# A change to a kernel

A Trainium2 kernel in raw Bass. Each change is traced through the code before it is run; then its result is given, and at the end why.

## The inputs

From the reference program:

~~~python
kernel_name = 'mk_conv_preact_d2_conv_nchw384_r2_940166'
~~~

The reference program's inputs, by name, type and shape:

~~~text
x: float32 [32, 192, 56, 56]
L0_conv_weight: float32 [192, 1, 31, 31]
L0_conv_bias_term: float32 [192]
L1_conv_weight_coord: float32 [1, 4, 2]
L1_conv_radius: float32 [1, 4, 1, 1]
L1_conv_weights: float32 [1, 192, 4]
~~~

## The kernel

This version passes the check below. Parts that the changes do not touch are left out, as marked.

~~~python
from contextlib import ExitStack
import concourse.bass as bass
from concourse import mybir
ALU = mybir.AluOpType
ACT = mybir.ActivationFunctionType
AX_X = mybir.AxisListType.X
F32 = mybir.dt.float32
F32R = mybir.dt.float32r
P = 128
B, C, H, W = 32, 192, 56, 56
GROUPS = 32
CG = C // GROUPS
BANDS = 4
HB = 16
HB_LAST = H - (BANDS - 1) * HB
RUN = HB * W
HALF = RUN // 2
HALVES = H * W // HALF
M = 2 * H
JW = W // 2
N = JW * B
BANK = 512
JH = JW // 2
# ... lines 24 to 46 stand in the diff
SECOND_SLOTS = [s for s in range(SLOTS) if PATTERN[s][0] == SECOND]
LATE_SLOTS = [s for s in SECOND_SLOTS if PATTERN[s][1] >= CG - 2]
NORM_STEPS = 22
class Filter:
    def __init__(self, K, first_pair):
        self.K = K
        self.pad = K // 2
        self.first_pair = first_pair
        self.offset = -1 - 2 * first_pair
        self.d0 = -((self.pad + self.offset + 1) // 2)
# ... lines 57 to 63 stand in the diff
        self.windows = []
        for q in range(BANDS):
            first, last = HB * q, min(H, HB * q + HB) - 1
# ... lines 67 to 69 left out
        self.padded = self.L * self.period + self.margin * self.cell
    def taps(self, parity_in, parity_out):
        rest = parity_in - parity_out + self.offset + self.pad
# ... lines 73 to 87 stand in the diff
        return list(range(SLOTS))
    return [s for s in range(SLOTS) if 0 <= channel(i, s)[1] < GROUPS]
def channel(i, s):
    conv, c = PATTERN[s]
    return conv, (i if conv == FIRST else i - 2 if s in LATE_SLOTS else i - 1), c
def job(i, s):
    if isinstance(i, int) and not 2 <= i < GROUPS:
        return sum(len(slots(k)) for k in range(i)) + slots(i).index(s)
# ... lines 96 to 101 stand in the diff
    while at >= len(here):
        at -= len(here)
        i = i + 1
# ... lines 105 to 108 left out
def earlier(i, s):
    here = slots(i)
    if s != here[0]:
        return i, here[here.index(s) - 1]
# ... lines 113 to 119 stand in the diff
def on_gpsimd(i):
    return not isinstance(i, int) or i >= 2
def norm2_group(i, s):
# ... lines 123 to 133 left out
def norm2_ordinal(i):
    return 2 * GROUPS - 1 if isinstance(i, int) and i == GROUPS - 1 else i * 2 + 2
def positive(value):
    return not isinstance(value, int) or value > 0
def conv_norm_kernel(nc, x, weight1, bias, coord, radius, weight2, out):
    f1, f2 = Filter(K1, -1), Filter(K2, 0)
    with ExitStack() as ctx:
        def sb(name, shape, dt=F32):
            return ctx.enter_context(nc.sbuf_tensor(name, shape, dt))
        def sem(name):
            return ctx.enter_context(nc.semaphore(name))
# ... lines 145 to 152 stand in the diff
        toep2 = sb("toep2", [P, T_RING, f2.block], F32R)
        bias_all = sb("bias_all", [P, C])
        part1 = sb("part1", [P, 2, CG, 6])
        part2 = sb("part2", [P, 2, CG, 6])
        norm1 = sb("norm1", [P, 2])
        norm2 = sb("norm2", [P, 2])
        agg = sb("agg", [P, 2, 2])
        halves = sb("halves", [B, 2, HALVES])
# ... lines 161 to 180 stand in the diff
        x_landed = sem("x_landed")
        w_landed = sem("w_landed")
        w_later_landed = sem("w_later_landed")
        bias_landed = sem("bias_landed")
        params_landed = sem("params_landed")
        toep1_landed = [sem(f"toep1_landed{k}") for k in range(T_RING)]
        toep2_landed = [sem(f"toep2_landed{k}") for k in range(T_RING)]
        bufs_zeroed = sem("bufs_zeroed")
        area2_zeroed = sem("area2_zeroed")
        area1_zeroed = sem("area1_zeroed")
        sums_ready = sem("sums_ready")
# ... lines 192 to 199 left out
        w_lo_ready = sem("w_lo_ready")
        padded_stored = sem("padded_stored")
        parts1_ready = sem("parts1_ready")
        parts2_ready = sem("parts2_ready")
        norm_chain = sem("norm_chain")
        var_ready = sem("var_ready")
        std_ready = sem("std_ready")
        xn_ready = sem("xn_ready")
        xt_ready = sem("xt_ready")
        xd_ready = sem("xd_ready")
        hi_ready = sem("hi_ready")
# ... lines 211 to 217 stand in the diff
        out_stored = sem("out_stored")
# ... lines 219 to 247 stand in the diff
        def padded_rows(k, u, part):
            f = STAGES[k][0][0]
            rows = padded(k, u)[:, 0:f.L * f.period].rearrange("p (m r o e) -> p e r o m", m=f.L, o=2, e=2)
            return rows[:, part, f.margin:f.margin + f.K, :, :]
        def margins(k, u):
            f = STAGES[k][0][0]
            rows = padded(k, u)[:, 0:f.L * f.period].rearrange("p (m n) -> p m n", m=f.L)
            return rows[:, :, 0:f.margin * f.cell], padded(k, u)[:, f.L * f.period:]
        def untapped(k, u):
            f, _, e = STAGES[k][u]
            places = []
            for o in range(2):
# ... lines 260 to 266 stand in the diff
            return images[:, k, :].rearrange("p (h w) -> p h w", w=WP)
        def xt_view(start, dims):
            return bass.AP(xt, start * B, [[N_T * B, P]] + dims)
        def transposed():
            return xt_view(AT_ODD, [[B, JE], [(AT_EVEN + 1 - AT_ODD) * B, 2], [1, B]])
        def shifted_even():
            return xt_view(AT_EVEN, [[B, 2], [1, N_D]])
        def repeated_odd():
# ... lines 275 to 283 stand in the diff
            return raw[:, g % X_RING, c * RUN:(c + 1) * RUN]
        def band_rows(q):
            return HB if q < BANDS - 1 else HB_LAST
# ... lines 287 to 295 left out
        def _(sp):
# ... lines 297 to 299 left out
            def load_toeplitz(m, place, f, padded, toep, landed):
                for q in range(BANDS):
                    (lo, hi), rows = f.windows[q], band_rows(q)
                    first = HB - rows
                    for e in range(2):
                        src = bass.AP(padded, m * (2 * f.padded) + e * f.padded + (lo - HB * q + f.pad + first) * f.cell,
# ... lines 306 to 308 left out
                        sp.dma_start(slabs[:, :, lo * f.cell:hi * f.cell].bitcast(F32), src).then_inc(landed[place], 16)
# ... lines 310 to 313 left out
            def store(g, c0, c1):
                for q in range(BANDS):
                    sp.dma_start(dram_band(out_dram, g, q, c0, c1), raw_band(g, q, c0, c1)).then_inc(out_stored, 16)
# ... lines 317 to 328 stand in the diff
                    issued[0] += 1
            def filters_stored():
                sp.wait_ge(padded_stored, 16 * issued[0])
            store_filters(0, 0, CG)
            filters_stored()
            sp.wait_ge(toep_zeroed, 1)
# ... lines 335 to 337 left out
            def filters_and_first_loads(k):
                if k == 1:
                    store_filters(0, CP // 2, CP)
# ... lines 341 to 346 stand in the diff
                    filters_stored()
                    sp.wait_ge(toep_zeroed, 2)
# ... lines 349 to 361 stand in the diff
                if not isinstance(m, int) or m < C:
                    (load_toeplitz1 if conv == FIRST else load_toeplitz2)(m, c % T_RING)
            def iteration(i):
                for s in slots(i):
                    n = job(i, s)
                    if positive(n):
                        sp.wait_ge(conv_done, n)
# ... lines 369 to 371 left out
                    if s == 5 and not (isinstance(i, int) and i < 2):
                        sp.wait_ge(residual_added, job(i, 3) + 1)
                        store(i - 2, CG // 2, CG)
                    if s == 7 and not (isinstance(i, int) and (i == 0 or i + 2 >= GROUPS)):
# ... lines 376 to 381 stand in the diff
                        store(i - 1, 0, CG // 2)
            iteration(0)
            iteration(1)
# ... lines 385 to 388 left out
            for c in range(CG // 2, CG):
                sp.wait_ge(residual_added, SLOTS * GROUPS - (CG - 1 - c))
                store(GROUPS - 1, c, c + 1)
            sp.wait_ge(out_stored, 16 * BANDS * (2 * GROUPS + CG // 2 - 1))
        @block.gpsimd
        def _(pool):
# ... lines 395 to 425 left out
            def filters_low(k):
                for u, (f, t, e) in enumerate(STAGES[k]):
                    done = BEFORE[k] + u
# ... lines 429 to 437 stand in the diff
                                            ).then_inc(w_lo_ready, 1)
                    pool.wait_ge(w_hi_ready, 2 * done + 2)
                    nc.gpsimd.tensor_tensor(low[:, :, :, f.D:f.L], work_sums(k, u), high[:, :, :, f.D:f.L], ALU.subtract
                                            ).then_inc(w_lo_ready, 1)
                    pool.wait_ge(w_lo_ready, 2 * (done + 1))
                    if WORKS[k] == 1 and u == 0:
                        for x in untapped(k, 1):
# ... lines 445 to 451 stand in the diff
                nc.gpsimd.memset(cleared[-1], 0.0).then_inc(zeroed, 1)
                pool.wait_ge(zeroed, 1)
            nc.gpsimd.memset(toep1[:].bitcast(F32), 0.0).then_inc(toep_zeroed, 1)
# ... lines 455 to 458 left out
            pool.wait_ge(w_lo_ready, 2 * BEFORE[1])
# ... lines 460 to 465 left out
            pool.wait_ge(padded_stored, 16 * 10)
            clear(2, area1_zeroed)
            filters_low(2)
# ... lines 469 to 477 stand in the diff
            with pool.Fori(2, GROUPS) as i:
                iteration(i)
            iteration(GROUPS)
            iteration(GROUPS + 1)
        @block.scalar
        def _(act):
            def normalise(i, s):
                n = job(i, s)
                conv, g, c = channel(i, s)
                norm = norm1 if conv == FIRST else norm2
                if c == 0:
                    act.wait_ge(norm_chain, (norm_ordinal(conv, g) + 1) * NORM_STEPS)
                if positive(n + 1 - I_RING):
                    act.wait_ge(xt_ready, n + 1 - I_RING)
                nc.scalar.activation(image(ring(i, s, I_RING))[:, :, 1:1 + W], raw_rows(g, c), ACT.Identity,
                                     bias=norm[:, 0:1], scale=norm[:, 1:2]).then_inc(xn_ready, 1)
# ... lines 494 to 514 stand in the diff
            def lay_taps(k, u):
# ... lines 516 to 522 stand in the diff
                    nc.scalar.activation(work(k, u)[:, :, o, first:first + count],
                                         taps[:, ::-1, column:column + 2 * count - 1:2], ACT.Copy).then_inc(taps_laid, 1)
            def high_taps(k, u):
                f, done = STAGES[k][u][0], BEFORE[k] + u
# ... lines 527 to 537 stand in the diff
            act.dma_start(w2_src[:], weight2.rearrange("o (t p) n -> p t (o n)", p=CP)).then_inc(params_landed, 16)
            act.dma_start(coord_all[:], coord.rearrange("o n e -> o (n e)").to_broadcast([CP, POINTS * 2])).then_inc(params_landed, 16)
            act.dma_start(radius_all[:], radius.rearrange("o n a b -> o (n a b)").to_broadcast([CP, POINTS])).then_inc(params_landed, 16)
            act.wait_ge(w_landed, 16)
            act.wait_ge(bufs_zeroed, BUFS_ZEROED)
# ... lines 543 to 555 left out
            def filter_share(n):
# ... lines 557 to 569 left out
                if n == 4:
                    act.wait_ge(area1_zeroed, 1)
                    act.wait_ge(w_later_landed, 16)
                    lay_taps(2, 0)
                    high_taps(2, 0)
# ... lines 575 to 580 stand in the diff
                peeled = isinstance(i, int)
                for s in slots(i):
                    after, then = later(i, s, AHEAD), later(i, s, AHEAD + 1)
                    group2 = norm2_group(i, s)
# ... lines 585 to 596 left out
                        copy_p2(i, s)
                    if peeled and i == 0 and job(i, s) == CG - 1 - AHEAD:
# ... lines 599 to 605 stand in the diff
            with act.Fori(2, GROUPS - 1) as i:
                iteration(i)
            for k in range(GROUPS - 1, GROUPS + 2):
# ... lines 609 to 623 stand in the diff
                link(nc.vector.bn_aggr(agg[0:B * (BANDS - 1), 1, :],
                                       parts[0:B * (BANDS - 1), 1].rearrange("p c k -> p (c k)")))
                settle()
                for q in range(BANDS):
# ... lines 628 to 633 stand in the diff
                link(nc.vector.tensor_scalar(small[:, 6:7], small[:, 0:1], 1.0 / HALVES, None, ALU.mult))
                settle()
# ... lines 636 to 643 left out
                nc.vector.tensor_scalar(small[:, 4:5], small[:, 3:4], 1.0 / HALVES, EPS, ALU.mult, ALU.add).then_inc(var_ready, 1)
# ... lines 645 to 652 left out
                settle()
                link(nc.vector.tensor_tensor(small[:, 7:8], small[:, 7:8], small[:, 0:1], ALU.mult))
# ... lines 655 to 664 stand in the diff
                    nc.vector.bn_stats(parts[0:held, k, c, :], raw_channel(g, c)[0:held, k * HALF:(k + 1) * HALF]
                                       ).then_inc(parts_ready, 1)
            def transpose_in(i, s):
                n = job(i, s)
                dve.wait_ge(xn_ready, n + 1)
                if positive(n):
                    dve.wait_ge(lo_ready, n)
                nc.vector.transpose(transposed(), blocks(image(ring(i, s, I_RING)))[:, :, ::-1, :]).then_inc(xt_ready, 1)
# ... lines 673 to 708 stand in the diff
                    dve.wait_ge(residual_added, job(i, s) + 1)
                    nc.vector.memset(wait_carrier[:], 0.0)
                conv, g, c = channel(i, s)
                statistics(part2, parts2_ready, g, c, halves)
            for u in range(len(STAGES[0])):
                for part in margins(0, u):
# ... lines 715 to 721 stand in the diff
            dve.wait_ge(bufs_zeroed, BUFS_ZEROED)
            nc.vector.memset(acc[B * (BANDS - 1):P], 0.0).then_inc(acc_zeroed, 1)
            def sum_taps(u):
# ... lines 725 to 739 stand in the diff
                dve.wait_ge(x0_landed[k], 16 * BANDS)
                for c in (2 * k, 2 * k + 1):
# ... lines 742 to 757 left out
            def iteration(i):
                peeled = isinstance(i, int)
                for s in slots(i):
                    conv, g, c = channel(i, s)
                    n = job(i, s)
                    after, before = later(i, s, AHEAD), earlier(i, s)
# ... lines 764 to 777 stand in the diff
                        if after and not on_gpsimd(after[0]):
                            differences(*after)
# ... lines 780 to 783 left out
                            statistics2(i, 0)
                        if s in measured and s == min(measured):
# ... lines 786 to 793 stand in the diff
                        outputs(i, s)
                        transpose_out(i, s)
# ... lines 796 to 832 left out
        @block.tensor
        def _(pe):
# ... lines 835 to 857 stand in the diff
                    pe.wait_ge(lo_ready, n + 1)
                    if positive(n + 1 - P_RING):
                        pe.wait_ge(y_ready, n + 1 - P_RING)
                    conv, g, c = channel(i, s)
                    f, toep, landed = (f1, toep1, toep1_landed) if conv == FIRST else (f2, toep2, toep2_landed)
                    pe.wait_ge(landed[c % T_RING], g * (16 * 2 * BANDS * CG // T_RING) + 16 * 2 * BANDS * (c // T_RING + 1))
# ... lines 864 to 885 left out
~~~

## The check

Each version is built for the chip and then run in the instruction-level simulator with its race detector on. The run must end, and the outputs must be finite and agree with the reference within bounds. A version can fail by a data race, a semaphore race, a deadlock, NaN or inf, wrong values, a read of memory that it has not written, or a refusal by the build. The simulator fills memory that was never written with NaN and refuses most reads of bytes that still belong to an earlier tile.

## Change 1, to the kernel above

~~~diff
--- before.py
+++ after.py
@@ -24,23 +24,29 @@
 WP = W + 4
 JE = JH + 1
 N_D = JE * B
-N_OP = 3 * N_D
+JQ = JH // 2
+JZ = JQ + 1
+N_HALVED = 3 * JZ
+N_OP = {1: (2 * JE + N_HALVED) * B, 2: 3 * N_D}
 AT_EVEN = 0
 AT_D = JE + 1
-AT_ODD = AT_D + 2 * JE
-N_T = AT_ODD + JE
+AT_D2 = AT_D + 2 * JE
+AT_ODD = AT_D2 + 2 * JZ + 1
+N_T = AT_ODD + JE + 1
 CP = 96
 CT = C // CP
 K1, K2 = 31, 11
 POINTS = 4
 EPS = 1e-5
 X_RING = 4
-H_RING = 3
 P_RING = 2
 T_RING = 2
 I_RING = 1
 AHEAD = 2
 FIRST, SECOND = 1, 2
+F_PLACES = 2
+PLACES = [0, N_OP[1], 2 * N_OP[1]]
+N_PLACES = 2 * N_OP[1] + N_OP[2]
 PATTERN = [x for c in range(CG) for x in ((FIRST, c), (SECOND, (c - 2) % CG))]
 SLOTS = len(PATTERN)
 FIRST_SLOTS = [s for s in range(SLOTS) if PATTERN[s][0] == FIRST]
@@ -57,7 +63,10 @@
         self.D = (self.pad - self.offset + 1) // 2 - self.d0 + 1
         assert self.d0 % 2 == 0 and self.D % 2 == 0
         self.ms = range(self.d0 // 2, self.d0 // 2 + self.D // 2)
-        self.L = self.D + self.D // 2
+        self.halved = self.D // 4 if first_pair else 0
+        self.sums = self.D // 2 + self.halved
+        self.sum_steps = 3 if self.halved else 2
+        self.L = self.D + self.sums
         self.cell = 4
         self.slab = H * self.cell
         self.block = self.L * self.slab
@@ -73,15 +82,21 @@
         column = rest % 2
         return column, (column - rest) // 2 - self.d0, len(range(column, self.K, 2))
     def products(self):
-        if self.first_pair == 0:
-            b, d3, d1 = (0, -1, JH), (JE, 0, JE), (2 * JE, -1, JE)
-        else:
-            d1, d3, b = (0, -3, JE), (JE, -3, JE), (2 * JE, -3, JE)
         taps = range(self.D // 2)
+        if not self.halved:
+            return [
+                (0, 0, 0, -1, JH, JH, [(m, self.D + m) for m in taps]),
+                (1, 0, 2 * JE, -1, JE, JH, [(m, 2 * m) for m in taps]),
+                (2, 0, JE, 0, JE, JH, [(m, 2 * m + 1) for m in taps]),
+            ]
+        first_sum, first_halved = self.D, self.D + self.D // 2
+        pairs_of_taps = range(self.halved)
         return [
-            (*b, [(m, self.D + m) for m in taps]),
-            (*d1, [(m, 2 * m) for m in taps]),
-            (*d3, [(m, 2 * m + 1) for m in taps]),
+            (0, 0, 2 * JE + 2 * JZ, -1, JZ, JQ, [(n, first_halved + n) for n in pairs_of_taps]),
+            (0, JQ, 2 * JE, -1, JZ, JQ, [(n, first_sum + 2 * n) for n in pairs_of_taps]),
+            (3, 0, 2 * JE + JZ, -1, JZ, JQ, [(n, first_sum + 2 * n + 1) for n in pairs_of_taps]),
+            (1, 0, 0, -3, JE, JH, [(m, 2 * m) for m in taps]),
+            (2, 0, JE, -3, JE, JH, [(m, 2 * m + 1) for m in taps]),
         ]
 def slots(i):
     if not isinstance(i, int) or 2 <= i < GROUPS:
@@ -96,6 +111,24 @@
     return i * SLOTS + (s + CG - 2 - SLOTS)
 def ring(i, s, size):
     return job(i if isinstance(i, int) else 2, s) % size
+def first_ordinal(i, s):
+    return i * CG + PATTERN[s][1]
+LAST_SHORT = 8
+def place(i, s):
+    if isinstance(i, int) and i >= GROUPS:
+        return PLACES[(job(i, s) - (GROUPS * SLOTS - LAST_SHORT)) % 3]
+    return PLACES[PATTERN[s][1] % F_PLACES] if PATTERN[s][0] == FIRST else PLACES[F_PLACES]
+def place_free(i, s):
+    if isinstance(i, int) and i >= GROUPS:
+        return job(i, s) - 2
+    conv, n = PATTERN[s][0], job(i, s)
+    if conv == FIRST:
+        if isinstance(i, int) and i < 2:
+            firsts = [(a, b) for a in range(2) for b in slots(a) if PATTERN[b][0] == FIRST]
+            at = firsts.index((i, s)) - F_PLACES
+            return job(*firsts[at]) + 1 if at >= 0 else 0
+        return n - 3
+    return n - 1
 def later(i, s, k):
     here = slots(i)
     at = here.index(s) + k
@@ -113,7 +146,7 @@
     if isinstance(i, int) and i == 0:
         return None
     return i - 1, slots(i - 1)[-1]
-MEASURED = {0: [0], 1: [1], 4: [2, 3], 6: [4, 5]}
+MEASURED = {0: [0, 1], 1: [2], 4: [3], 6: [4, 5]}
 MEASURED_SECOND_GROUP = {6: [0, 1, 2], 8: [3, 4, 5]}
 NORM1_SLOT = 8
 LAST_FIRST = FIRST_SLOTS[-1]
@@ -145,8 +178,8 @@
         raw = sb("raw", [P, X_RING, CG * RUN])
         images = sb("images", [P, I_RING, HB * WP])
         xt = sb("xt", [P, N_T * B])
-        x_hi = sb("x_hi", [P, H_RING, N_OP], F32R)
-        x_lo = sb("x_lo", [P, H_RING, N_OP], F32R)
+        x_hi = sb("x_hi", [P, N_PLACES], F32R)
+        x_lo = sb("x_lo", [P, N_PLACES], F32R)
         p2 = sb("p2", [P, JH * B])
         yt = sb("yt", [P, N])
         toep1 = sb("toep1", [P, T_RING, f1.block], F32R)
@@ -161,20 +194,11 @@
         halves_tmp = sb("halves_tmp", [B, 2, HALVES])
         small = sb("small", [B, 8])
         wait_carrier = sb("wait_carrier", [1, 1])
-        w1_later = sb("w1_later", [CP, K1 * K1])
         w2_src = sb("w2_src", [CP, CT, POINTS])
         coord_all = sb("coord_all", [CP, POINTS * 2])
         radius_all = sb("radius_all", [CP, POINTS])
         radius_inverse = sb("radius_inverse", [CP, POINTS])
-        lin = sb("lin", [CP, 2, K2])
-        dist = sb("dist", [CP, 2, K2])
-        dist_raw = sb("dist_raw", [CP, 2, K2])
-        dist_part = sb("dist_part", [CP, 2, K2])
-        hat = sb("hat", [CP, K2 * K2])
-        hat_part = sb("hat_part", [CP, K2 * K2])
-        taps2 = sb("taps2", [CP, CT, K2 * K2])
-        acc = ctx.enter_context(nc.psum_tensor("acc", [P, P_RING, 3, BANK], F32))
-        y_image = ctx.enter_context(nc.psum_tensor("y_image", [P, 2 * BANK], F32))
+        acc = ctx.enter_context(nc.psum_tensor("acc", [P, P_RING, 4, BANK], F32))
         padded1 = nc.dram_tensor("padded1", [C, 2, f1.padded], F32)
         padded2 = nc.dram_tensor("padded2", [C, 2, f2.padded], F32)
         x0_landed = [sem(f"x0_landed{k}") for k in range(CG // 2)]
@@ -211,7 +235,9 @@
         lo_ready = sem("lo_ready")
         p2_done = sem("p2_done")
         conv_done = sem("conv_done")
+        u_done = sem("u_done")
         p2_copied = sem("p2_copied")
+        comb_ready = sem("comb_ready")
         y_ready = sem("y_ready")
         image_ready = sem("image_ready")
         residual_added = sem("residual_added")
@@ -219,29 +245,53 @@
         x_dram = x.rearrange("b (g c) h w -> b g c (h w)", c=CG)
         out_dram = out.rearrange("b (g c) h w -> b g c (h w)", c=CG)
         spare = raw[0:CP, 1:X_RING, :].rearrange("p g n -> p (g n)")
+        W1_FIRST = 2 * f1.padded
         AREAS = [[0, f1.padded],
-                 [2 * f1.padded + K1 * K1 + k * f2.padded for k in range(4)],
-                 [CG * RUN, CG * RUN + f1.padded]]
-        W1_FIRST = 2 * f1.padded
-        WORK_START = [W1_FIRST + K1 * K1, AREAS[1][3] + f2.padded, CG * RUN + 2 * f1.padded]
+                 [W1_FIRST + K1 * K1 + k * f2.padded for k in range(4)],
+                 [2 * CG * RUN, 2 * CG * RUN]]
+        WORK_START = [W1_FIRST + K1 * K1, AREAS[1][3] + f2.padded, CG * RUN]
         WORKS = [2, 2, 1]
         w1_first = spare[:, W1_FIRST:W1_FIRST + K1 * K1]
+        def piece(start, size):
+            return spare[:, start:start + size]
+        w1_later = piece(CG * RUN + f1.K * 2 * (f1.D + f1.sums), K1 * K1)
+        assert CG * RUN + f1.K * 2 * (f1.D + f1.sums) + K1 * K1 <= 2 * CG * RUN
+        assert AREAS[2][0] + f1.padded <= (X_RING - 1) * CG * RUN
+        TEMPS = WORK_START[0] + 2 * f1.K * 2 * (f1.D + f1.sums)
+        lin = piece(TEMPS, 2 * K2).rearrange("p (a k) -> p a k", a=2)
+        dist = piece(TEMPS + 2 * K2, 2 * K2).rearrange("p (a k) -> p a k", a=2)
+        dist_raw = piece(TEMPS + 4 * K2, 2 * K2).rearrange("p (a k) -> p a k", a=2)
+        dist_part = piece(TEMPS + 6 * K2, 2 * K2).rearrange("p (a k) -> p a k", a=2)
+        hat = piece(TEMPS + 8 * K2, K2 * K2)
+        hat_part = piece(TEMPS + 8 * K2 + K2 * K2, K2 * K2)
+        TAPS2 = WORK_START[1] + 2 * f2.K * 2 * (f2.D + f2.sums)
+        assert TEMPS + 8 * K2 + 2 * K2 * K2 <= TAPS2
+        taps2 = piece(TAPS2, CT * K2 * K2).rearrange("p (t n) -> p t n", t=CT)
+        assert TAPS2 + CT * K2 * K2 <= (X_RING - 1) * CG * RUN
         STAGES = [[(f1, 0, 0), (f1, 0, 1)],
                   [(f2, 0, 0), (f2, 0, 1), (f2, 1, 0), (f2, 1, 1)],
                   [(f1, 1, 0), (f1, 1, 1)]]
         BEFORE = [0, 2, 6, 8]
+        def sums_done(k, u):
+            units = [f for stage in STAGES for f, _, _ in stage][:BEFORE[k] + u + 1]
+            return sum(f.sum_steps for f in units)
         def scratch(k, u):
             f = STAGES[k][0][0]
-            return WORK_START[k] + (u % WORKS[k]) * (f.K * 3 * f.D)
+            return WORK_START[k] + (u % WORKS[k]) * (f.K * 2 * (f.D + f.sums))
         def work(k, u):
             f = STAGES[k][0][0]
             start = scratch(k, u)
-            assert start + f.K * 3 * f.D <= (X_RING - 1) * CG * RUN
+            assert start + f.K * 2 * (f.D + f.sums) <= (X_RING - 1) * CG * RUN
             return spare[:, start:start + f.K * 2 * f.D].rearrange("p (k o d) -> p k o d", o=2, d=f.D)
         def work_sums(k, u):
             f = STAGES[k][0][0]
             start = scratch(k, u) + f.K * 2 * f.D
-            return spare[:, start:start + f.K * f.D].rearrange("p (k o d) -> p k o d", o=2, d=f.D // 2)
+            return spare[:, start:start + f.K * 2 * f.sums].rearrange("p (k o d) -> p k o d", o=2, d=f.sums)
+        def add_halved(k, u, engine):
+            f = STAGES[k][u][0]
+            sums = work_sums(k, u)
+            return engine.tensor_tensor(sums[:, :, :, f.D // 2:], sums[:, :, :, 0:f.D // 2:2],
+                                        sums[:, :, :, 1:f.D // 2:2], ALU.add)
         def padded(k, u):
             f = STAGES[k][0][0]
             return spare[:, AREAS[k][u]:AREAS[k][u] + f.padded]
@@ -260,7 +310,7 @@
                 _, first, count = f.taps(e, o)
                 places += [work(k, u)[:, :, o, d:d + 1] for d in range(f.D) if not first <= d < first + count]
             return places
-        BUFS_ZEROED = 1 + 2 * I_RING + sum(len(margins(0, u)) + len(untapped(0, u)) for u in range(len(STAGES[0])))
+        BUFS_ZEROED = 3 + 2 * I_RING + sum(len(margins(0, u)) + len(untapped(0, u)) for u in range(len(STAGES[0])))
         def pairs(tile):
             return tile.rearrange("p (j b) -> p j b", b=B)
         def image(k):
@@ -275,9 +325,28 @@
             return xt_view(AT_ODD, [[0, 2], [1, N_D]])
         def differences_held():
             return xt_view(AT_D, [[N_D, 2], [1, N_D]])
-        def operand(s):
-            start = AT_D if PATTERN[s][0] == FIRST else AT_EVEN + 1
-            return xt[:, start * B:start * B + N_OP]
+        def differences_of_halves():
+            members, evens = [2 * B, JZ], [1, B]
+            return (xt_view(AT_D2, [[JZ * B, 2], [1, JZ * B]]),
+                    xt_view(AT_ODD - 1, [[2 * B, 2], members, evens]), xt_view(AT_ODD, [[0, 2], members, evens]))
+        def operand_parts(i, s, tile):
+            at, conv = place(i, s), PATTERN[s][0]
+            if conv == SECOND:
+                return [(xt[:, (AT_EVEN + 1) * B:(AT_EVEN + 1) * B + N_OP[2]], tile[:, at:at + N_OP[2]])]
+            size = (AT_ODD - 1 - AT_D) * B
+            return [(xt[:, AT_D * B:AT_D * B + size], tile[:, at:at + size]),
+                    (xt_view(AT_ODD, [[2 * B, JZ], [1, B]]), pairs(tile[:, at + size:at + N_OP[1]]))]
+        def sums_view(i, s):
+            return bass.AP(acc, ring(i, s, P_RING) * 4 * BANK + JQ * B,
+                           [[P_RING * 4 * BANK, P], [3 * BANK - JQ * B, 2], [B, JQ], [1, B]])
+        def p2_common():
+            return bass.AP(p2, B, [[JH * B, P], [0, 2], [2 * B, JQ], [1, B]])
+        def p2_odd():
+            return bass.AP(p2, B, [[JH * B, P], [2 * B, JQ], [1, B]])
+        def p2_by_parity():
+            return bass.AP(p2, 0, [[JH * B, P], [B, 2], [2 * B, JQ], [1, B]])
+        def outer(i, s):
+            return acc[:, ring(i, s, P_RING), 1:3, 0:JH * B]
         def raw_rows(g, c):
             return raw_channel(g, c).rearrange("p (h w) -> p h w", w=W)
         def raw_channel(g, c):
@@ -317,12 +386,13 @@
             for c in range(0, CG, 2):
                 for q in range(BANDS):
                     sp.dma_start(raw_band(0, q, c, c + 2), dram_band(x_dram, 0, q, c, c + 2)).then_inc(x0_landed[c // 2], 16)
-            sp.dma_start(w1_later[:], weight1[CP:2 * CP].rearrange("p o h w -> p (o h w)")).then_inc(w_later_landed, 16)
             sp.dma_start(bias_all[:], bias.rearrange("(o c) -> o c", o=1).to_broadcast([P, C])).then_inc(bias_landed, 16)
             issued = [0]
-            def store_filters(k, first=0, last=CP):
-                sp.wait_ge(w_lo_ready, 2 * BEFORE[k + 1])
-                for u, (f, t, e) in enumerate(STAGES[k]):
+            def store_filters(k, first=0, last=CP, units=None):
+                units = units or range(len(STAGES[k]))
+                sp.wait_ge(w_lo_ready, 2 * (BEFORE[k] + units[-1] + 1))
+                for u in units:
+                    f, t, e = STAGES[k][u]
                     target = padded1 if f is f1 else padded2
                     sp.dma_start(target[t * CP + first:t * CP + last, e, :], padded(k, u)[first:last, :]
                                  ).then_inc(padded_stored, 16)
@@ -341,6 +411,7 @@
                 if k == 2:
                     filters_stored()
                     load_x(1)
+                    sp.dma_start(w1_later, weight1[CP:2 * CP].rearrange("p o h w -> p (o h w)")).then_inc(w_later_landed, 16)
                 if k == 3:
                     store_filters(1)
                 if k == 4:
@@ -349,13 +420,14 @@
                     for m in range(T_RING):
                         load_toeplitz2(m, m)
                 if k == 5:
-                    store_filters(2, 0, CP // 3)
-                if k == 6:
-                    store_filters(2, CP // 3, CP)
-                if k == 7:
-                    filters_stored()
+                    store_filters(2, units=[0])
+                if k == 8:
+                    sp.wait_ge(w_lo_ready, 2 * BEFORE[3])
                     sp.wait_ge(x_landed, 16 * BANDS)
                     load_x(2)
+                    store_filters(2, 0, CP // 2, units=[1])
+                if k == 9:
+                    store_filters(2, CP // 2, CP, units=[1])
             def next_toeplitz(i, s):
                 conv, g, c = channel(i, s)
                 m = g * CG + (c + T_RING)
@@ -376,6 +448,8 @@
                         if positive(i - 1):
                             sp.wait_ge(out_stored, (i - 1) * (16 * BANDS * 2))
                         sp.wait_ge(x_landed, (i + 1) * (16 * BANDS))
+                        if isinstance(i, int) and i == 1:
+                            filters_stored()
                         load_x(i + 2)
                     if s == SLOTS - 1:
                         sp.wait_ge(residual_added, job(i, 9) + 1)
@@ -429,9 +503,12 @@
                     pool.wait_ge(taps_laid, 2 * (done + 1))
                     pair = work(k, u).rearrange("p k o (m s) -> p k o s m", s=2)
                     for o in range(2):
-                        nc.gpsimd.tensor_tensor(work_sums(k, u)[:, :, o, :], pair[:, :, o, 0, :], pair[:, :, o, 1, :],
+                        nc.gpsimd.tensor_tensor(work_sums(k, u)[:, :, o, 0:f.D // 2], pair[:, :, o, 0, :], pair[:, :, o, 1, :],
                                                 ALU.add).then_inc(sums_ready, 1)
-                    pool.wait_ge(sums_ready, 2 * (done + 1))
+                    if f.halved:
+                        pool.wait_ge(sums_ready, sums_done(k, u) - 1)
+                        add_halved(k, u, nc.gpsimd).then_inc(sums_ready, 1)
+                    pool.wait_ge(sums_ready, sums_done(k, u))
                     low, high = padded_rows(k, u, 1).bitcast(F32R), padded_rows(k, u, 0)
                     pool.wait_ge(w_hi_ready, 2 * done + 1)
                     nc.gpsimd.tensor_tensor(low[:, :, :, 0:f.D], work(k, u), high[:, :, :, 0:f.D], ALU.subtract
@@ -445,7 +522,7 @@
                             nc.gpsimd.memset(x, 0.0).then_inc(untapped_cleared, 1)
                         pool.wait_ge(untapped_cleared, len(untapped(k, 1)))
             def clear(k, zeroed):
-                cleared = [x for u in range(len(STAGES[k])) for x in margins(k, u)]
+                cleared = [x for u in range(len(set(AREAS[k]))) for x in margins(k, u)]
                 cleared += [x for u in range(WORKS[k]) for x in untapped(k, u)]
                 for x in cleared[:-1]:
                     nc.gpsimd.memset(x, 0.0)
@@ -469,9 +546,12 @@
             def differences(i, s):
                 n = job(i, s)
                 pool.wait_ge(xt_ready, n + 1)
-                sequences = (shifted_even(), repeated_odd())
-                nc.gpsimd.tensor_tensor(differences_held(), *(sequences if PATTERN[s][0] == FIRST else sequences[::-1]),
-                                        ALU.subtract).then_inc(xd_ready, 1)
+                if PATTERN[s][0] == FIRST:
+                    nc.gpsimd.tensor_tensor(differences_held(), shifted_even(), repeated_odd(), ALU.subtract)
+                    nc.gpsimd.tensor_tensor(*differences_of_halves(), ALU.subtract).then_inc(xd_ready, 1)
+                else:
+                    nc.gpsimd.tensor_tensor(differences_held(), repeated_odd(), shifted_even(), ALU.subtract
+                                            ).then_inc(xd_ready, 1)
             def iteration(i):
                 for s in slots(i):
                     differences(i, s)
@@ -494,21 +574,25 @@
             def high(i, s):
                 n = job(i, s)
                 act.wait_ge(xd_ready, n + 1)
-                if positive(n - (H_RING - 1)):
-                    act.wait_ge(conv_done, n - (H_RING - 1))
-                nc.scalar.activation(x_hi[:, ring(i, s, H_RING), :], operand(s), ACT.Copy).then_inc(hi_ready, 1)
+                free = place_free(i, s)
+                if positive(free):
+                    act.wait_ge(conv_done, free)
+                parts = operand_parts(i, s, x_hi)
+                for source, high_part in parts[:-1]:
+                    nc.scalar.activation(high_part, source, ACT.Copy)
+                source, high_part = parts[-1]
+                nc.scalar.activation(high_part, source, ACT.Copy).then_inc(hi_ready, 1)
             def copy_p2(i, s):
                 n = job(i, s)
                 conv, g, c = channel(i, s)
                 act.wait_ge(p2_done, n + 1)
                 if positive(n):
                     act.wait_ge(y_ready, n)
-                product = acc[:, ring(i, s, P_RING), 0, 0:JH * B]
                 if conv == FIRST:
-                    nc.scalar.activation(p2[:], product, ACT.Identity, bias=bias_all[:, bass.ds(g * CG + c, 1)]
+                    nc.scalar.activation(p2_odd(), pairs(acc[:, ring(i, s, P_RING), 0, 0:JQ * B]), ACT.Identity, bias=bias_all[:, bass.ds(g * CG + c, 1)]
                                          ).then_inc(p2_copied, 1)
                 else:
-                    nc.scalar.activation(p2[:], product, ACT.Copy).then_inc(p2_copied, 1)
+                    nc.scalar.activation(p2[:], acc[:, ring(i, s, P_RING), 0, 0:JH * B], ACT.Copy).then_inc(p2_copied, 1)
             def root(f):
                 act.wait_ge(var_ready, f + 1)
                 nc.scalar.activation(small[:, 5:6], small[:, 4:5], ACT.Sqrt).then_inc(std_ready, 1)
@@ -516,7 +600,7 @@
                 f, t, e = STAGES[k][u]
                 if u >= WORKS[k]:
                     act.wait_ge(w_lo_ready, 2 * (BEFORE[k] + u - WORKS[k] + 1))
-                source = (taps2[:, t, :] if f is f2 else w1_later[:] if t else w1_first)
+                source = (taps2[:, t, :] if f is f2 else w1_later if t else w1_first)
                 taps = source.rearrange("p (h w) -> p h w", w=f.K)
                 for o in range(2):
                     column, first, count = f.taps(e, o)
@@ -527,11 +611,12 @@
                 act.wait_ge(taps_laid, 2 * (done + 1))
                 if WORKS[k] == 1 and u == 1:
                     act.wait_ge(untapped_cleared, len(untapped(k, 1)))
+                    act.wait_ge(padded_stored, 16 * 11)
                 nc.scalar.activation(padded_rows(k, u, 0).bitcast(F32R)[:, :, :, 0:f.D], work(k, u), ACT.Copy
                                      ).then_inc(w_hi_ready, 1)
             def high_sums(k, u):
                 f, done = STAGES[k][u][0], BEFORE[k] + u
-                act.wait_ge(sums_ready, 2 * (done + 1))
+                act.wait_ge(sums_ready, sums_done(k, u))
                 nc.scalar.activation(padded_rows(k, u, 0).bitcast(F32R)[:, :, :, f.D:f.L], work_sums(k, u), ACT.Copy
                                      ).then_inc(w_hi_ready, 1)
             act.dma_start(w1_first, weight1[0:CP].rearrange("p o h w -> p (o h w)")).then_inc(w_landed, 16)
@@ -575,6 +660,7 @@
                     high_sums(2, 0)
                 if n == 5:
                     lay_taps(2, 1)
+                if n == 6:
                     high_taps(2, 1)
                     high_sums(2, 1)
             def iteration(i):
@@ -599,7 +685,7 @@
                         root(1)
                     if then:
                         normalise(*then)
-                    if peeled and i == 0:
+                    if peeled and i < 2:
                         filter_share(job(i, s))
             iteration(0)
             iteration(1)
@@ -609,15 +695,14 @@
                 iteration(k)
         @block.vector
         def _(dve):
-            def normalisation(f, g, parts, parts_ready, norm, normalised=None):
-                done = [0]
-                def link(ins):
-                    done[0] += 1
-                    ins.then_inc(norm_chain, 1)
+            done = [0]
+            def link(ins):
+                done[0] += 1
+                ins.then_inc(norm_chain, 1)
+            def normalisation_begins(f, g, parts, parts_ready):
+                done[0] = 0
                 def settle():
                     dve.wait_ge(norm_chain, f * NORM_STEPS + done[0])
-                if normalised is not None:
-                    dve.wait_ge(xn_ready, normalised)
                 dve.wait_ge(parts_ready, (g + 1) * (2 * CG))
                 nc.vector.memset(small[:, 1:2], 0.0)
                 link(nc.vector.bn_aggr(agg[:, 0, :], parts[:, 0].rearrange("p c k -> p (c k)")))
@@ -628,6 +713,9 @@
                     held = min(2, HALVES - 2 * q)
                     link(nc.vector.tensor_copy(halves[:, :, 2 * q:2 * q + held].rearrange("b s k -> b k s"),
                                                agg[B * q:B * q + B, 0:held, :]))
+            def normalisation_ends(f, norm, normalised=None):
+                def settle():
+                    dve.wait_ge(norm_chain, f * NORM_STEPS + done[0])
                 settle()
                 link(nc.vector.tensor_reduce(small[:, 0:1], halves[:, 0, :], AX_X, ALU.add))
                 settle()
@@ -655,10 +743,15 @@
                 settle()
                 link(nc.vector.scalar_tensor_tensor(small[:, 6:7], small[:, 6:7], -1.0, small[:, 7:8], ALU.mult, ALU.mult))
                 settle()
+                if normalised is not None:
+                    dve.wait_ge(xn_ready, normalised)
                 for q in range(BANDS):
                     link(nc.vector.tensor_copy(norm[B * q:B * q + B, :], small[:, 6:8]))
                 settle()
                 assert done[0] == NORM_STEPS
+            def normalisation(f, g, parts, parts_ready, norm, normalised=None):
+                normalisation_begins(f, g, parts, parts_ready)
+                normalisation_ends(f, norm, normalised)
             def statistics(parts, parts_ready, g, c, halves=(0, 1)):
                 for k in halves:
                     held = P if k == 0 else B * (BANDS - 1)
@@ -673,36 +766,48 @@
             def differences(i, s):
                 n = job(i, s)
                 dve.wait_ge(xt_ready, n + 1)
-                sequences = (shifted_even(), repeated_odd())
-                nc.vector.tensor_tensor(differences_held(), *(sequences if PATTERN[s][0] == FIRST else sequences[::-1]),
-                                        ALU.subtract).then_inc(xd_ready, 1)
+                if PATTERN[s][0] == FIRST:
+                    nc.vector.tensor_tensor(differences_held(), shifted_even(), repeated_odd(), ALU.subtract)
+                    nc.vector.tensor_tensor(*differences_of_halves(), ALU.subtract).then_inc(xd_ready, 1)
+                else:
+                    nc.vector.tensor_tensor(differences_held(), repeated_odd(), shifted_even(), ALU.subtract
+                                            ).then_inc(xd_ready, 1)
             def low(i, s):
                 n = job(i, s)
-                h = ring(i, s, H_RING)
                 dve.wait_ge(hi_ready, n + 1)
-                nc.vector.tensor_tensor(x_lo[:, h, :], operand(s), x_hi[:, h, :].bitcast(F32), ALU.subtract
-                                        ).then_inc(lo_ready, 1)
+                parts = [(source, low_part, high_part) for (source, low_part), (_, high_part)
+                         in zip(operand_parts(i, s, x_lo), operand_parts(i, s, x_hi))]
+                for source, low_part, high_part in parts[:-1]:
+                    nc.vector.tensor_tensor(low_part, source, high_part.bitcast(F32), ALU.subtract)
+                source, low_part, high_part = parts[-1]
+                nc.vector.tensor_tensor(low_part, source, high_part.bitcast(F32), ALU.subtract).then_inc(lo_ready, 1)
+            def combine(i, s):
+                f = first_ordinal(i, s)
+                dve.wait_ge(p2_copied, job(i, s) + 1)
+                dve.wait_ge(u_done, f + 1)
+                nc.vector.tensor_tensor(p2_by_parity(), sums_view(i, s), p2_common(), ALU.add).then_inc(comb_ready, 1)
             def outputs(i, s):
                 n = job(i, s)
-                dve.wait_ge(p2_copied, n + 1)
+                if PATTERN[s][0] == FIRST:
+                    dve.wait_ge(comb_ready, first_ordinal(i, s) + 1)
+                else:
+                    dve.wait_ge(p2_copied, n + 1)
                 dve.wait_ge(conv_done, n + 1)
-                if positive(n):
-                    dve.wait_ge(image_ready, n)
-                nc.vector.tensor_tensor(yt[:].rearrange("p (s n) -> p s n", s=2),
-                                        acc[:, ring(i, s, P_RING), 1:3, 0:JH * B],
-                                        p2[:].unsqueeze(1).to_broadcast([P, 2, JH * B]), ALU.add).then_inc(y_ready, 1)
+                nc.vector.tensor_tensor(outer(i, s), outer(i, s), p2[:].unsqueeze(1).to_broadcast([P, 2, JH * B]),
+                                        ALU.add).then_inc(y_ready, 1)
             def transpose_out(i, s):
                 n = job(i, s)
                 dve.wait_ge(y_ready, n + 1)
                 if positive(n):
                     dve.wait_ge(residual_added, n)
-                nc.vector.transpose(y_image[:, 0:N].rearrange("p (i s b) -> p s i b", s=2, b=B), pairs(yt[:])).then_inc(image_ready, 1)
+                nc.vector.transpose(yt[:].rearrange("p (i s b) -> p s i b", s=2, b=B),
+                                    outer(i, s).rearrange("p s (i b) -> p s i b", b=B)).then_inc(image_ready, 1)
             def add_residual(i, s):
                 n = job(i, s)
                 conv, g, c = channel(i, s)
                 dve.wait_ge(image_ready, n + 1)
                 rows = raw_rows(g, c).rearrange("p h (j e) -> p h j e", e=2)
-                nc.vector.tensor_tensor(rows, y_image[:, 0:N].rearrange("p (j h e) -> p h j e", h=HB, e=2), rows, ALU.add
+                nc.vector.tensor_tensor(rows, yt[:].rearrange("p (j h e) -> p h j e", h=HB, e=2), rows, ALU.add
                                         ).then_inc(residual_added, 1)
             def statistics2(i, s, halves=(0, 1)):
                 if halves[0] == 0:
@@ -715,7 +820,8 @@
                     nc.vector.memset(part, 0.0).then_inc(bufs_zeroed, 1)
                 for part in untapped(0, u):
                     nc.vector.memset(part, 0.0).then_inc(bufs_zeroed, 1)
-            nc.vector.memset(xt[:, AT_EVEN * B:(AT_EVEN + 1) * B], 0.0).then_inc(bufs_zeroed, 1)
+            for at in (AT_EVEN, AT_ODD - 1, AT_ODD + JE):
+                nc.vector.memset(xt[:, at * B:(at + 1) * B], 0.0).then_inc(bufs_zeroed, 1)
             for k in range(I_RING):
                 nc.vector.memset(image(k)[:, :, 0:1], 0.0).then_inc(bufs_zeroed, 1)
                 nc.vector.memset(image(k)[:, :, 1 + W:], 0.0).then_inc(bufs_zeroed, 1)
@@ -725,15 +831,17 @@
                 dve.wait_ge(taps_laid, 2 * (u + 1))
                 pair = work(0, u).rearrange("p k o (m s) -> p k o s m", s=2)
                 for o in range(2):
-                    nc.vector.tensor_tensor(work_sums(0, u)[:, :, o, :], pair[:, :, o, 0, :], pair[:, :, o, 1, :],
+                    nc.vector.tensor_tensor(work_sums(0, u)[:, :, o, 0:f1.D // 2], pair[:, :, o, 0, :], pair[:, :, o, 1, :],
                                             ALU.add).then_inc(sums_ready, 1)
+                dve.wait_ge(sums_ready, sums_done(0, u) - 1)
+                add_halved(0, u, nc.vector).then_inc(sums_ready, 1)
             def low_taps(u):
                 dve.wait_ge(w_hi_ready, 2 * u + 1)
                 nc.vector.tensor_tensor(padded_rows(0, u, 1).bitcast(F32R)[:, :, :, 0:f1.D], work(0, u),
                                         padded_rows(0, u, 0)[:, :, :, 0:f1.D], ALU.subtract).then_inc(w_lo_ready, 1)
             def low_sums(u):
                 dve.wait_ge(w_hi_ready, 2 * u + 2)
-                dve.wait_ge(sums_ready, 2 * (u + 1))
+                dve.wait_ge(sums_ready, sums_done(0, u))
                 nc.vector.tensor_tensor(padded_rows(0, u, 1).bitcast(F32R)[:, :, :, f1.D:f1.L], work_sums(0, u),
                                         padded_rows(0, u, 0)[:, :, :, f1.D:f1.L], ALU.subtract).then_inc(w_lo_ready, 1)
             def first_statistics(k):
@@ -764,14 +872,23 @@
                     measure_next = not (peeled and (i == 0 or i >= GROUPS - 1))
                     measured = (MEASURED_SECOND_GROUP if peeled and i == 1 else MEASURED) if measure_next else {}
                     group2 = norm2_group(i, s)
-                    after_norm2 = s == 2 and len(slots(i)) == SLOTS
+                    after_norm2 = s == 4 and len(slots(i)) == SLOTS
+                    early2 = s == 2 and group2 is not None
+                    early1 = s == NORM1_SLOT and measure_next and len(slots(i)) == SLOTS
                     measure_before = (before is not None and PATTERN[before[1]][0] == FIRST
                                       and not (before[1] == 0 and len(slots(i)) == SLOTS))
                     def second_normalisation():
                         if group2 is not None:
                             normalised = None if peeled and i == 1 else later(i, s, AHEAD if s == SLOTS - 1 else 1)
-                            normalisation(norm2_ordinal(group2), group2, part2, parts2_ready, norm2,
-                                          normalised and job(*normalised) + 1)
+                            normalised = normalised and job(*normalised) + 1
+                            if early2:
+                                normalisation_ends(norm2_ordinal(group2), norm2, normalised)
+                            else:
+                                normalisation(norm2_ordinal(group2), group2, part2, parts2_ready, norm2, normalised)
+                    if early2:
+                        normalisation_begins(norm2_ordinal(group2), group2, part2, parts2_ready)
+                    if early1:
+                        normalisation_begins(i * 2 + 1, i + 1, part1, parts1_ready)
                     if after:
                         transpose_in(*after)
                     if conv == FIRST:
@@ -786,8 +903,11 @@
                             dve.wait_ge(x_landed, (i + 1) * (16 * BANDS))
                         for c1 in measured.get(s, []):
                             statistics(part1, parts1_ready, i + 1, c1)
-                        if s == NORM1_SLOT and measure_next:
+                        if early1:
+                            normalisation_ends(i * 2 + 1, norm1, job(i, LAST_FIRST) + 1)
+                        elif s == NORM1_SLOT and measure_next:
                             normalisation(i * 2 + 1, i + 1, part1, parts1_ready, norm1, job(i, LAST_FIRST) + 1)
+                        combine(i, s)
                         low_first = after and not on_gpsimd(after[0])
                         if low_first:
                             low(*after)
@@ -835,23 +955,26 @@
             pe.wait_ge(acc_zeroed, 1)
             def toeplitz(toep, f, place, part, k):
                 return bass.AP(toep, place * f.block + k * f.slab + part, [[T_RING * f.block, P], [2, M]])
-            def convolve(i, s, f, toep, place):
-                n, h, p = job(i, s), ring(i, s, H_RING), ring(i, s, P_RING)
-                done = {0: p2_done, 2: conv_done}
-                for bank, (start, shift, held, matrices) in enumerate(f.products()):
+            def convolve(i, s, f, toep, place_of_toep):
+                n, at, p = job(i, s), place(i, s), ring(i, s, P_RING)
+                done = [p2_done, None, u_done, None, conv_done] if f.halved else [p2_done, None, conv_done]
+                before_outer = 3 if f.halved else 1
+                for k, (bank, column, start, shift, held, count, matrices) in enumerate(f.products()):
+                    if k == before_outer and positive(n + 1 - P_RING):
+                        pe.wait_ge(image_ready, n + 1 - P_RING)
                     def outputs(m):
-                        return max(0, -(m + shift)), min(JH, held - (m + shift))
+                        return max(0, -(m + shift)), min(count, held - (m + shift))
                     matrices = sorted(matrices, key=lambda x: outputs(x[0])[0] - outputs(x[0])[1])
-                    for m, k in matrices:
+                    for m, w in matrices:
                         j0, j1 = outputs(m)
-                        dst = acc[0:M, p, bank, j0 * B:j1 * B]
-                        cols = slice((start + j0 + m + shift) * B, (start + j1 + m + shift) * B)
+                        dst = acc[0:M, p, bank, (column + j0) * B:(column + j1) * B]
+                        cols = slice(at + (start + j0 + m + shift) * B, at + (start + j1 + m + shift) * B)
                         for part, src in ((0, x_hi), (0, x_lo), (1, x_hi)):
-                            last = nc.tensor.matmul(dst, toeplitz(toep, f, place, part, k), src[:, h, cols],
+                            last = nc.tensor.matmul(dst, toeplitz(toep, f, place_of_toep, part, w), src[:, cols],
                                                     start=(m == matrices[0][0] and part == 0 and src is x_hi),
                                                     stop=(m == matrices[-1][0] and part == 1), skip_group_check=True)
-                    if bank in done:
-                        last.then_inc(done[bank], 1)
+                    if done[k] is not None:
+                        last.then_inc(done[k], 1)
             def iteration(i):
                 for s in slots(i):
                     n = job(i, s)
~~~

### Trace

1. Hunks in order.
- Constants: `N_OP` per convolution, `xt` gains `AT_D2` and two more members, `H_RING` gives way to `PLACES`.
- `Filter`: `halved`, `sums`, longer `L`, five products for the first filter.
- `place`, `place_free`, `first_ordinal`; `MEASURED` shifts.
- Allocation: x_hi/x_lo flat, small filter buffers moved into `spare`, `acc` with 4 banks per ring slot, `y_image` gone; new semaphores `u_done`, `comb_ready`.
- Filter scratch layout, `sums_done`, `add_halved`, `AREAS[2]` shared by two units.
- Views for operands, sums and p2.
- sp: later `w1_later` load, filter stores by unit, one extra `filters_stored()`.
- pool and DVE: halved sums, two-part `differences`.
- act: split `high`, `copy_p2` through `p2_odd()`, filter shares.
- DVE: normalisation split, split `low`, `combine`, in-place `outputs`, transpose from PSUM to `yt`.
- pe: product loop with a column and a count, `image_ready` wait before the outer products.

2. Sizes. JH=14, JE=15, JQ=7, JZ=8. `N_OP[1]`=(30+24)*32=1728, `N_OP[2]`=1440, `N_PLACES`=4896. AT_D=16, AT_D2=46, AT_ODD=63, N_T=79. For f1: offset 1, d0=-8, D=16, halved 4, sums 12, L=28. For f2: D=6, L=9.

3. Does SBUF hold it? In bytes: raw 86016, images 3840, xt 10112, x_hi and x_lo 39168, p2 1792, yt 3584, toep1 2*28*224*4=50176, toep2 16128, bias_all 768, part1 and part2 576, the remaining small tensors 276. The sum is 212436, against about 208 KiB = 212992 in the Trainium skill's SBUF page. Rounding the small tensors to 32 bytes adds about 140. It fits narrowly. `acc` is 2*4*2 KiB = 16 KiB, exactly the eight banks, possible because `y_image` is gone.

4. Is the new product algebra right? The old bank 0 held u(j)=sum S_m O(j+m-3), m=0..7. With j=2q+r and k=q+n-1, the common term is (S_2n+S_2n+1) O(2k), then S_2n (O(2k-1)-O(2k)) for r=0 and S_2n+1 (O(2k+1)-O(2k)) for r=1. `differences_of_halves` reads from AT_ODD-1 with step 2B, giving O(2k-1) and O(2k+1). The end members 62 and 78 are written by `for at in (AT_EVEN, AT_ODD - 1, AT_ODD + JE)`. Operand starts: differences at 0 and JE, halved ones at 30 and 38, odd at 46. These match `products()`. The output view is [2,256] and the inputs are [2,8,32], with equal element counts. The Trainium skill does not say whether a builder wants equal shapes, so a small doubt stays.

5. Coverage of accumulation. For shift -1, held 8, count 7: n=0 gives 1..7, n=1 gives 0..7, n=2 gives 0..7, n=3 gives 0..6. The sort puts n=1 first, and it covers all seven. For shift -3, m=3 covers 0..14. The second group in bank 0 also uses start and clears that bank's bits, but the column 0 group is already complete, so its data stays.

6. Combine. `sums_view` starts at JQ*B in bank 0 and its second row lands at 3*BANK column 0, where products 1 and 2 write. One input is PSUM and the other SBUF, which is legal. The in-place order is even outputs first while reading odds, then odds onto themselves, so no value is lost. Bias is carried once in the common term and reaches both parities.

7. Places. FIRST alternates 0 and 1728, SECOND uses 3456. A middle FIRST job n replaces job n-4 and waits `conv_done` n-3; a SECOND replaces n-2 and waits n-1. In the tail, jobs before GROUPS number 6+10+360=376, so 8 remain, as `LAST_SHORT` says. Job 376 takes place 0 (last user 372, wait 374). Job 377 takes place 1 (user 374, wait 375). Job 378 takes place 2 (user 375, wait 376). Job 379 returns to place 0 (user 376, wait 377). All are safe.

8. In-place outputs on partitions 112..127. Matmuls write `acc[0:M]` with M=112, so there `outer` keeps growing by p2, which holds bias. It reaches the eight unused rows of the last band. Statistics hold only `B * (BANDS - 1)` partitions for the second half of a band, and the filter matrices are zeroed at those contraction rows. Values stay finite, so this does not reach an output.

9. Does the PE overwrite `outer` too early? Banks 1 and 2 of job n were last read by `transpose_out` of n-2, and `pe.wait_ge(image_ready, n + 1 - P_RING)` is n-1 completions, which includes job n-2. Bank 0 and bank 3 were read by `combine` of n-2, before `outputs`, covered by the `y_ready` wait. `combine(n)` needs only `u_done`, raised before the outer products, so no cycle appears.

10. What runs between `p2_done` and `copy_p2`? `done = [p2_done, None, u_done, None, conv_done]`: product 0, bank 0 columns 0..6, increments `p2_done`. The PE then goes on at once with product 1, tuple `(0, JQ, ...)`, which is bank 0 columns 7..13 in the same ring slot. Its only inner wait is at `before_outer` = 3. Meanwhile ACT runs `act.wait_ge(p2_done, n + 1)` and reads `acc[:, ring(i, s, P_RING), 0, 0:JQ * B]`.

11. Numbers for job 0: the PE finishes 4*3 matmuls in bank 0, columns 0..223, and `p2_done`=1. The next 12 matmuls write columns 224..447 of the same 2 KiB bank and the same partitions 0..111. ACT holds `p2_done` >= 1, and nothing makes it wait for `u_done`. Does disjoint columns help? No: the Trainium skill's PSUM page says a TensorE write and a ScalarE read on one bank and quadrant collide whichever columns they touch. The earlier form had only one product in bank 0, so the PE had left it by `p2_done`.

12. Do SECOND jobs share this? Their products use banks 0, 1, 2 once each, and `p2_done` follows the whole of bank 0. Only FIRST jobs are exposed. DVE's combine starts after `u_done`, when the PE is on banks 1 and 2, so it is clean.

13. Filter staging. `w1_later` lies in the raw slot 2 region and is loaded after `filters_stored()`; `load_x(2)` waits `w_lo_ready` 16; unit 1's high taps wait `padded_stored` 16*11 before reusing the shared area. The early store counts are partly in omitted lines and are not judged.

14. Weighing. Arithmetic, places, space and waits hold. The fault met first is the unordered ACT read against PE writes in bank 0 from job 0 on. The bytes are disjoint, so it shows only if bank conflicts are checked, which the check's scope makes likely. The view shapes of step 4 are a lesser risk. The forecast is a race on a PSUM bank.

Verdict before the run: it fails with a data race (chance of passing: 40 in 100).

### Result

The version failed with a data race.

~~~text
PsumBankConflict: PSUM bank conflict (core 0): Activation READ(acc) and the earlier PE WRITE(acc) both use PSUM bank 0, partitions 0-31, and nothing orders them: the earlier instruction is PE instruction #696 and engine Activation is only synchronized with PE instructions through #684.
Prior Instruction I-4511 :  PE Matmult out=[dt.float32@acc_set+224:[[4096, 112], [1, 192]]] in=[dt.float32r@x_hi_set+1024:[[4896, 128], [1, 192]], dt.float32r@toep1_set+4929:[[12544, 128], [2, 112]]] start_tensor_calc=False stop_tensor_calc=True tile_size=(128, 128) tile_position=(0, 0) 
Current Instruction I-1648 : ACT Activation wait:S[y_ready]>=8 out=[dt.float32@p2_set+32:[[448, 128], [64, 7], [1, 32]]] in=[dt.float32@acc_set:[[4096, 128], [1, 224]], dt.float32@bias_all_set+8:[[192, 128], [1, 1]], 1, 0] func=ActivationFunctionType.Identity  update:S[p2_copied]++1
~~~

## Trying a fix

Steps 10 and 11 found this fault. Activation is synchronized through PE #684, product 0's last matmul; #696, twelve later, ends product 1 at `acc_set+224`. The message names job 8 (`y_ready` 8), not job 0. `p2_done` must follow product 1, the last writer of bank 0.

~~~diff
--- before.py
+++ after.py
@@ -958,5 +958,5 @@
             def convolve(i, s, f, toep, place_of_toep):
                 n, at, p = job(i, s), place(i, s), ring(i, s, P_RING)
-                done = [p2_done, None, u_done, None, conv_done] if f.halved else [p2_done, None, conv_done]
+                done = [None, p2_done, u_done, None, conv_done] if f.halved else [p2_done, None, conv_done]
                 before_outer = 3 if f.halved else 1
                 for k, (bank, column, start, shift, held, count, matrices) in enumerate(f.products()):
~~~

After product 1 the PE moves to bank 3, then banks 1 and 2, so the read of bank 0 meets no open writer; job n+2 returns there only behind `y_ready`. No wait stands between products 0 and 1, so no cycle arises, and counts and space stay as they were. The risk is a hidden later fault: filter staging after job 8, the split normalisation in the loop, or the tail. Their printed waits agree, so passing is likelier. Chance of passing: 77 in 100.

The patched version passed the check.

The run confirms that `p2_done` after product 1 orders the copy behind both groups in bank 0; the patched version was not run on a chip. It cures the fault and adds no order beyond what bank 0 needs. It gives up the overlap of `copy_p2` with product 1 in FIRST jobs. SECOND jobs write bank 0 in one product, so their list needs no change.

## Why change 1 failed

The PSUM page of the Trainium skill decides it: two engines on one bank and quadrant must be ordered, even at disjoint columns. By that page a chip overlapping them raises `PSUM_COLLISION`, and the reader mostly gets wrong data. Before the change one product wrote bank 0, so `p2_done` closed it.

The trace in hindsight. The forecast of a race was right. Steps 10 and 11 decided it: `p2_done` no longer closes bank 0.

Step 14, "from job 0 on", does not fit the message, whose conflict is in job 8. Step 11's "nothing makes it wait for `u_done`" overlooks `place_free`: `high` of job 2 waits for `conv_done` 1, which implies job 0's `u_done`. `high` of job 10 demands only `conv_done` 8, which leaves job 8 open. Whether `high` runs before `copy_p2` rests on left-out lines. Middle FIRST jobs have no such cover, since n+2 waits only for n-1.

Step 1's "one extra `filters_stored()`" is a move: the diff takes the call out at `k == 7` and puts it into iteration 1. Step 9's "needs only `u_done`" leaves out `combine`'s wait for `p2_copied`. That copy waits for `p2_done` and for `y_ready` of the job before, and neither needs this job's outer products; what stands ahead of the copy on ACT is not traced here, but the pass shows that no cycle arises.

Step 5 holds and now carries weight: in the patched version each FIRST copy comes after product 1 has cleared the bank's bits, and the data of columns 0..6 stays.

The pass shows that the space of step 3 fits and that the unequal view shapes of step 4 are accepted, both unchanged by the patch. Step 13's early store counts rested on left-out lines; the pass shows no fault in them.

To carry over. When a change adds a second matmul group to a PSUM bank after the group whose completion releases another engine's read of it, check that the read and the added group are ordered wherever they share a quadrant of that bank: either the reader waits for the last group there, or the added group waits for the read. Disjoint columns do not separate them.
